# A change to a kernel

A Trainium2 kernel in raw Bass for eight cores. Each change is traced through the code before it is run; then its result is given, and at the end why.

## The inputs

From the reference program:

~~~python
kernel_name = 'mk_seq_preln_d1_jaxref_1024_5f565c'
def setup_inputs(seed: int = 0):
    np.random.seed(seed)
    _w = jnp.asarray
    def _L0_attn_setup():
        import jax, jax.numpy as jnp
        import numpy as np
        D_MODEL = 1024
        N_HEADS = 16
        DH = D_MODEL // N_HEADS
        B, T = (4, 2048)
        ROPE_BASE = 10000.0
        EPS = 1e-06
        def _rope(q, k, base=ROPE_BASE):
            half = q.shape[-1] // 2
            freqs = jnp.arange(half, dtype=q.dtype)
            inv_freq = base ** (-freqs / half)
            pos = jnp.arange(q.shape[2], dtype=q.dtype)
            ang = pos[:, None] * inv_freq[None, :]
            c = jnp.cos(ang)[None, None]
            s = jnp.sin(ang)[None, None]
            def rot(x):
                x1 = x[..., :half]
                x2 = x[..., half:2 * half]
                return jnp.concatenate([x1 * c - x2 * s, x1 * s + x2 * c], axis=-1)
            return (rot(q), rot(k))
        def _phi(x):
            return jax.nn.elu(x) + 1.0
        def _forward(x, Wq, Wk, Wv, Wo):
            Bx, Tx, D = x.shape
            H, dh = (N_HEADS, D // N_HEADS)
            q = (x @ Wq.T).reshape(Bx, Tx, H, dh).transpose(0, 2, 1, 3)
            k = (x @ Wk.T).reshape(Bx, Tx, H, dh).transpose(0, 2, 1, 3)
            v = (x @ Wv.T).reshape(Bx, Tx, H, dh).transpose(0, 2, 1, 3)
            q, k = _rope(q, k)
            q = _phi(q)
            k = _phi(k)
            qT = q.transpose(2, 0, 1, 3)
            kT = k.transpose(2, 0, 1, 3)
            vT = v.transpose(2, 0, 1, 3)
            def step(carry, qkv):
                K_sum, KV = carry
                q_t, k_t, v_t = qkv
                K_sum = K_sum + k_t
                KV = KV + k_t[..., :, None] * v_t[..., None, :]
                num = jnp.einsum('bhd,bhde->bhe', q_t, KV)
                den = jnp.maximum(jnp.einsum('bhd,bhd->bh', q_t, K_sum), EPS)
                return ((K_sum, KV), num / den[..., None])
            init = (jnp.zeros((Bx, H, dh), x.dtype), jnp.zeros((Bx, H, dh, dh), x.dtype))
            _, Y = jax.lax.scan(step, init, (qT, kT, vT))
            Y = Y.transpose(1, 0, 2, 3).reshape(Bx, Tx, D)
            return Y @ Wo.T
        key = jax.random.key(seed)
        kx, kq, kk, kv, ko = jax.random.split(key, 5)
        scale = 0.02
        return {'x': jax.random.normal(kx, (B, T, D_MODEL), jnp.float32), 'Wq': jax.random.normal(kq, (D_MODEL, D_MODEL), jnp.float32) * scale, 'Wk': jax.random.normal(kk, (D_MODEL, D_MODEL), jnp.float32) * scale, 'Wv': jax.random.normal(kv, (D_MODEL, D_MODEL), jnp.float32) * scale, 'Wo': jax.random.normal(ko, (D_MODEL, D_MODEL), jnp.float32) * scale}
    _L0_attn_in = _L0_attn_setup()
    def _L0_ffn_setup():
        import jax, jax.numpy as jnp
        import numpy as np
        key = jax.random.key(seed)
        kx, kw = jax.random.split(key)
        x = jax.random.normal(kx, (32, 4096, 1024), dtype=jnp.float32)
        weight = jax.random.normal(kw, (1024, 1024), dtype=jnp.float32) * 0.01
        return {'x': x, 'weight': weight}
    _L0_ffn_in = _L0_ffn_setup()
    _d = {
        "L0_attn_x": _L0_attn_in["x"],
        "L0_attn_Wq": _L0_attn_in["Wq"],
        "L0_attn_Wk": _L0_attn_in["Wk"],
        "L0_attn_Wv": _L0_attn_in["Wv"],
        "L0_attn_Wo": _L0_attn_in["Wo"],
        "L0_ffn_weight": _L0_ffn_in["weight"],
    }
    _x0 = _d["L0_attn_x"]
    _d["L0_attn_x"] = jax.random.normal(jax.random.fold_in(jax.random.key(seed), 1), (8, 4096, 1024), dtype=_x0.dtype)
    del _x0
    return _d
~~~

## The kernel

This version passes the check below. Parts that the changes do not touch are left out, as marked.

~~~python
import numpy as np
import ml_dtypes
import concourse.bass as bass
import concourse.mybir as mybir
from concourse.bass_utils import run_bass_kernel_spmd
from contextlib import ExitStack
F32 = mybir.dt.float32
BF16 = mybir.dt.bfloat16
AF = mybir.ActivationFunctionType
ALU = mybir.AluOpType
T_SEQ = 4096
D = 1024
H = 16
CH = 128
N = T_SEQ // CH
N_CORES = 8
EPS_LN = 1e-5
# ... lines 18 to 24 stand in the diff
def bank_of(h):
    return 2 * (h // 8) + h % 2, h // 2 % 4
V_FIRST = {2: 0, 0: 1, 1: 2}
def qk_done(c, half=1):
    return 2 * c + half + 1
def v_rank(c):
    return V_FIRST.get(c, c)
# ... lines 32 to 38 stand in the diff
SLOT7 = 130
def has(c):
    return 0 <= c < N
def build_program():
    nc = bass.Bass("TRN2", target_bir_lowering=False)
    x_d = nc.dram_tensor("x", [T_SEQ, D], F32, kind="ExternalInput").ap()
# ... lines 45 to 49 left out
    tabC_d = nc.dram_tensor("tabC", [128, N * 32], BF16, kind="ExternalInput").ap()
    tabS_d = nc.dram_tensor("tabS", [128, N * 64], BF16, kind="ExternalInput").ap()
    mask_d = nc.dram_tensor("mask", [128, 128], BF16, kind="ExternalInput").ap()
    ident_d = nc.dram_tensor("ident", [128, 128], BF16, kind="ExternalInput").ap()
    out_d = nc.dram_tensor("out", [T_SEQ, D], F32, kind="ExternalOutput").ap()
    with ExitStack() as es:
# ... lines 56 to 59 left out
        def sem(name):
            return es.enter_context(nc.semaphore(name))
        wq, wk, wv, wo, wf = [sb(n, [128, 8 * D]) for n in ("wq", "wk", "wv", "wo", "wf")]
        tabC = sb("tabC_s", [128, N * 32])
        tabS = sb("tabS_s", [128, N * 64])
        maskt = sb("mask_s", [128, 128])
        ident = sb("ident_s", [128, 128])
        xs = [sb(f"xs{i}", [128, D], F32) for i in range(NX)]
        xr = [sb(f"xr{i}", [128, D], F32) for i in range(NR)]
        ln1 = [sb(f"lnA{i}", [128, D]) for i in range(2)]
        ln1T = [sb(f"lnAT{i}", [128, 8, 128]) for i in range(4)]
# ... lines 71 to 76 left out
        kT = [sb(f"kT{i}", [128, 8, 128]) for i in range(2)]
# ... lines 78 to 85 left out
        warm = sb("warm", [128, 1], F32)
        bn = sb("bn", [128, 24], F32)
        mv = sb("mv", [128, 4], F32)
        lnv = sb("lnv", [128, 2], F32)
        rstd = sb("rstd", [128, 2], F32)
# ... lines 91 to 97 stand in the diff
        s_out = [sem(f"st_out{i}") for i in range(NR)]
        s_last = sem("st_last")
        d_1T, d_2T, d_qT, d_kT, d_YT = [[sem(f"d_{n}{i}") for i in range(2)]
                                        for n in ("1T", "2T", "qT", "kT", "YT")]
        p_T, p_q, p_k, p_v, p_wo, p_ff, p_A, p_Y, p_kv = [
            sem(f"p_{n}") for n in ("T", "q", "k", "v", "wo", "ff", "A", "Y", "kv")]
        a_T, a_sign, a_q, a_k, a_v, a_A, a_kvs, a_ex = [
            sem(f"a_{n}") for n in ("T", "sign", "q", "k", "v", "A", "kvs", "ex")]
        a_lnv, a_rstd, a_ln1, a_ln2 = [sem(f"a_{n}") for n in ("lnv", "rstd", "ln1", "ln2")]
        v_init, v_T, v_bn, v_aggr, v_nmr, v_den, v_y, v_clr, v_rope, v_phi, v_mask, v_res1, v_res2 = [
            sem(f"v_{n}") for n in ("init", "T", "bn", "aggr", "nmr", "den", "y", "clr", "rope",
                                    "phi", "mask", "res1", "res2")]
        block = es.enter_context(nc.Block())
        def slot(c):
            return 16 * (c // 2 + 1)
        def slot1(c):
            return 16 * ((c - 5) // 2 + 1)
        def slotq(c):
            return 16 * (c // 2)
        T_LN = {0: 0, 1: 1, 2: 2, 3: 3, 4: 8}
# ... lines 118 to 125 stand in the diff
            return xs[c % NX] if c >= N - 3 else xr[c % NR]
        def ln2_buf(c):
            return ln1[c % 2] if c >= N - 4 else ln2
        def ln2T_buf(c):
            return ln1T[c % 4] if c >= N - 4 else ln2T[c % 2]
# ... lines 131 to 137 left out
        def _(pe):
# ... lines 139 to 144 left out
            def transpose(n, src):
                if n >= 2:
                    pe.wait_ge(a_T, n)
                    pe.wait_ge(v_T, v_T_done(n))
                for half, dst in enumerate((bank(4), bank(5)) if n == 1 else (kva, kvb)):
                    for j in range(4):
                        k = 4 * half + j
                        m = pe.matmul(dst[:, j * 128:j * 128 + 128], src[:, k * 128:k * 128 + 128],
                                      ident[:], start=True, stop=True, skip_group_check=True)
# ... lines 154 to 161 left out
                pe.wait_ge(v_phi, unit(c, 1) + 1)
                transpose(T_K[c], phi[c % 3][:, D:2 * D])
            def first_slice(w, name, a, chunks, done):
                pe.wait_ge(s_w[name][a], 16)
                for c in chunks:
# ... lines 167 to 173 stand in the diff
                            pe.wait_ge(a_k, qk_done(c, half))
                        for k in (2 * a, 2 * a + 1):
                            m = pe.matmul(bank(2 * c + half), ln1T[c][:, k, :],
                                          w[:, k * D + half * 512:k * D + half * 512 + 512],
                                          start=(k == 0), stop=(k == 7), skip_group_check=True)
# ... lines 179 to 183 left out
            def scores_ready(c):
                if c < 2:
                    pe.wait_ge(a_T, T_K[c] + 1)
                else:
                    pe.wait_ge(d_qT[c % 2], slotq(c))
                    pe.wait_ge(d_kT[c % 2], slotq(c))
            def scores(c):
                for g in range(2):
                    for j in range(4):
                        a = 4 * g + j
                        for par in range(2):
                            rows = slice(64 * par, 64 * par + 64)
                            m = pe.matmul(
                                R[:, (2 * g + par) * 512 + j * 128:
                                  (2 * g + par) * 512 + j * 128 + 128],
                                kT[c % 2][rows, a, :], qT[c % 3][rows, a, :],
                                start=True, stop=True, skip_group_check=True)
                    m.then_inc(p_A, 1)
            def zero_state():
                pe.wait_ge(a_T, 9)
                pe.wait_ge(v_T, v_T_done(9))
# ... lines 205 to 208 left out
            def update_ready(c):
                if c > 0:
                    pe.wait_ge(a_kvs, 3 * c)
                    pe.wait_ge(v_clr, c)
                pe.wait_ge(v_phi, unit(c, 1) + 1)
            def update(c):
                va = vaug[c % NV]
                for a in range(8):
                    for par in range(2):
                        h = 2 * a + par
                        m = pe.matmul(kv_slot(a, par),
                                      phi[c % 3][:, D + h * 64:D + h * 64 + 64],
                                      va[:, h * 65:h * 65 + 65],
                                      start=False, stop=(c == N - 2), skip_group_check=True)
                m.then_inc(p_kv, 1)
# ... lines 224 to 233 left out
            def from_chunk(c):
                va = vaug[c % NV]
                for n, h in enumerate(Y_HEADS):
                    b, j = bank_of(h)
                    m = pe.matmul(y_cols(n), Asb[c % 2][:, (4 * b + j) * 128:(4 * b + j) * 128 + 128],
                                  va[:, h * 65:h * 65 + 65],
# ... lines 240 to 246 stand in the diff
                for half in range(2):
                    if free:
                        pe.wait_ge(free, first + half)
                    proj_half(b + half, YT[c % 4], wo, half, p_wo)
            def ffn(c, free=None, first=0):
                b = FF_BANK.get(c, 2)
                pe.wait_ge(d_2T[c % 2], slot(c))
                for half in range(2):
                    if free:
                        pe.wait_ge(free, first + half)
                    proj_half(b + half, ln2T_buf(c), wf, half, p_ff)
            def warm_up(n):
                for _ in range(n):
# ... lines 260 to 266 stand in the diff
            first_slice(wq, "wq", 0, (0,), p_q)
            ln_transpose(1)
            for a in (0, 1):
                first_slice(wq, "wq", a, (1,) if a == 0 else (0, 1), p_q)
            ln_transpose(2)
            for a in (0, 1):
                first_slice(wq, "wq", a, (2,), p_q)
            first_slice(wq, "wq", 2, (0, 1, 2), p_q)
# ... lines 275 to 281 stand in the diff
            for a in (1, 2):
                first_slice(wk, "wk", a, (0, 1, 2), p_k)
            pe.wait_ge(a_q, qk_done(3))
            q_transpose(0)
            first_slice(wk, "wk", 3, (0,), p_k)
# ... lines 287 to 289 left out
            proj_half(6, ln1T[3], wk, 0, p_k)
            first_slice(wv, "wv", 0, (0, 1, 2), p_v)
            proj_half(7, ln1T[3], wk, 1, p_k)
# ... lines 293 to 299 left out
            for half in range(2):
                pe.wait_ge(a_v, v_done(2, half))
                proj_half(4 + half, ln1T[3], wv, half, p_v)
# ... lines 303 to 307 left out
            pe.wait_ge(v_T, v_T_done(9))
            for half in range(2):
                pe.wait_ge(a_v, v_done(3, half))
                proj_half(4 + half, ln1T[0], wq, half, p_q)
# ... lines 312 to 315 left out
            update(0)
            pe.wait_ge(a_A, 4)
# ... lines 318 to 321 left out
            for half in range(2):
                pe.wait_ge(a_A, 4 + half + 1)
                proj_half(half, ln1T[0], wk, half, p_k)
            pe.wait_ge(v_y, 2 * (1))
            for half in range(2):
                proj_half(4 + half, ln1T[0], wv, half, p_v)
            update_ready(1)
            scores_ready(2)
            pe.wait_ge(a_A, 8)
            pe.wait_ge(a_k, qk_done(4))
            update(1)
# ... lines 333 to 338 left out
            for half in range(2):
                pe.wait_ge(a_A, 8 + half + 1)
                proj_half(half, ln1T[1], wq, half, p_q)
            pe.wait_ge(v_y, 2 * (2))
            for half in range(2):
                proj_half(4 + half, ln1T[1], wk, half, p_k)
            update_ready(2)
            scores_ready(3)
            pe.wait_ge(a_A, 12)
            pe.wait_ge(a_q, qk_done(5))
            update(2)
# ... lines 350 to 356 left out
            wo_proj(0, a_A, 13)
            pe.wait_ge(v_y, 2 * (3))
            for half in range(2):
                proj_half(4 + half, ln1T[1], wv, half, p_v)
            update_ready(3)
            scores_ready(4)
            pe.wait_ge(a_A, 16)
            pe.wait_ge(v_res1, 2)
            update(3)
# ... lines 366 to 370 left out
            for i in ITER:
                qb, kb = (0, 2) if i == I0 else (4, 0)
                pe.wait_ge(d_1T[i % 2], slot1(i))
                for half in range(2):
                    if i == I0:
                        pe.wait_ge(a_A, 4 * (i - 2) + half + 1)
                    else:
                        pe.wait_ge(v_y, 2 * (i - 2))
                    proj_half(qb + half, ln1T[i % 4], wq, half, p_q)
                for half in range(2):
                    if i == I0:
                        pe.wait_ge(a_A, 4 * (i - 2) + half + 3)
                    else:
                        pe.wait_ge(v_res1, 2 * (i - 6) + half + 1)
                    proj_half(kb + half, ln1T[i % 4], wk, half, p_k)
                if i == I0:
# ... lines 387 to 389 left out
                proj_half(4, ln1T[i % 4], wv, 0, p_v)
# ... lines 391 to 394 left out
                pe.wait_ge(a_A, 4 * (i - 1))
                if i > I0 + 1:
                    pe.wait_ge(v_res2, 2 * (i - 7))
                proj_half(5, ln1T[i % 4], wv, 1, p_v)
                pe.wait_ge(a_k, qk_done(i))
                update(i - 2)
                scores(i - 1)
                pe.wait_ge(a_v, v_done(i))
                from_state(i - 2)
                from_chunk(i - 2)
                wo_proj(i - 5, a_A, 4 * (i - 1) + 1)
                if i == I0 + 1:
                    pe.wait_ge(a_sign, WS)
# ... lines 408 to 427 stand in the diff
            pe.wait_ge(v_clr, N - 1)
# ... lines 429 to 443 stand in the diff
        def _(ve):
            n_bn = n_aggr = 0
            Ra = R[:, 4 * 512:6 * 512].rearrange("p (b w) -> p b w", w=512)
            Ra = Ra[:, :, 0:455].rearrange("p b (j e) -> p b j e", e=65)
            Rc = kvb[:, 0:130].rearrange("p (j e) -> p j e", e=65)
            def divide(c):
# ... lines 450 to 458 left out
                if c > 1:
                    ve.wait_ge(d_YT[c % 2], slot(c - 2))
# ... lines 461 to 471 left out
                if c < N - 1:
                    ve.wait_ge(v_y, 2 * c + 2)
                    ve.memset(kvb[:, 0:130], 0.0).then_inc(v_clr, 1)
            def ln_moments(c1, c2):
                nonlocal n_bn, n_aggr
                step = c1
                if has(c2):
                    ve.wait_ge(v_res1, 2 * (c2 + 1))
# ... lines 480 to 483 left out
                if has(c1):
                    if c1 < NR:
                        ve.wait_ge(s_x0[c1], 16)
# ... lines 487 to 501 left out
            def ln_bias(c1, c2):
                ve.wait_ge(v_aggr, n_aggr)
                ve.wait_ge(a_rstd, c1 + 1)
                if has(c1 - 1):
                    ve.wait_ge(a_ln1, c1)
                if has(c2 - 1):
                    ve.wait_ge(a_ln2, c2)
                ve.scalar_tensor_tensor(
                    out=nmr[:], in0=mv[:].rearrange("p (l s) -> p l s", s=2)[:, :, 0],
                    scalar=-1.0, in1=rstd[:], op0=ALU.mult,
                    op1=ALU.mult).then_inc(v_nmr, 1)
            def ln_stats(c1, c2):
                ln_moments(c1, c2)
                ln_bias(c1, c2)
# ... lines 516 to 520 left out
            def rope_products(c, part=0):
                own, turned = cols_of(c, part)
                t, r = qk[c % 3][:, own], rot[:, turned]
                swapped = t.rearrange("p (h x j) -> p h x j", x=2, j=32)[:, :, ::-1, :]
                u, heads = unit(c, part), H if c < 4 else 2 * H
                if u == 0:
# ... lines 527 to 534 stand in the diff
                    ve.wait_ge(a_k, qk_done(c))
                if c >= 4:
                    ve.wait_ge(v_phi, u)
                elif u >= 2:
                    ve.wait_ge(v_phi, u - 1)
                ve.tensor_tensor(
                    out=r.rearrange("p (h x j) -> p h x j", x=2, j=32), in0=swapped,
                    in1=tabS[:, c * 64:(c + 1) * 64].rearrange("p (x j) -> p x j", x=2)
# ... lines 543 to 545 left out
                ve.tensor_tensor(
                    out=t.rearrange("p (g j) -> p g j", j=32),
                    in0=t.rearrange("p (g j) -> p g j", j=32),
                    in1=tabC[:, c * 32:(c + 1) * 32].unsqueeze(1)
                    .broadcast_to([128, 2 * heads, 32]),
                    op=ALU.mult).then_inc(v_rope, 1)
            def rope_parts(c, part=0):
                own, turned = cols_of(c, part)
                t, r, u = qk[c % 3][:, own], rot[:, turned], unit(c, part)
                ve.wait_ge(v_rope, 5 * u + 2)
                ve.tensor_tensor(out=r, in0=r, in1=t, op=ALU.add).then_inc(v_rope, 1)
                ve.wait_ge(v_rope, 5 * u + 3)
                ve.tensor_scalar(out=t, in0=r, scalar1=0.0, scalar2=None,
                                 op0=ALU.min).then_inc(v_rope, 1)
                ve.wait_ge(v_rope, 5 * u + 4)
                ve.tensor_scalar(out=r, in0=r, scalar1=0.0, scalar2=None,
                                 op0=ALU.max).then_inc(v_rope, 1)
            def rope(c):
                rope_products(c)
                rope_parts(c)
            def feature(c, part=0):
                own, turned = cols_of(c, part)
                u = unit(c, part)
                ve.wait_ge(a_ex, u + 1)
                ve.wait_ge(v_rope, 5 * u + 5)
                if c >= 5:
                    ve.wait_ge(p_kv, c - 2)
                    ve.wait_ge(d_qT[(c - 3) % 2], slotq(c - 3))
                    ve.wait_ge(d_kT[(c - 3) % 2], slotq(c - 3))
                elif c == 4 or (c == 3 and part == 1):
                    ve.wait_ge(p_kv, c - 2)
                    ve.wait_ge(p_T, 2 * (T_K[c - 3] + 1))
                elif c == 3:
                    ve.wait_ge(p_T, 2 * (T_Q[0] + 1))
                ve.tensor_tensor(out=phi[c % 3][:, own], in0=rot[:, turned],
                                 in1=qk[c % 3][:, own], op=ALU.add).then_inc(v_phi, 1)
            def causal(c):
                if c == 0:
                    ve.wait_ge(s_t["mask"], 16)
                ve.wait_ge(a_A, 4 * (c + 1))
                av = Asb[c % 2][:].rearrange("p (h t) -> p h t", t=128)
                ve.tensor_tensor(out=av, in0=av,
                                 in1=maskt[:].unsqueeze(1).broadcast_to([128, H, 128]),
                                 op=ALU.mult).then_inc(v_mask, 1)
            def t_evict(n, dst):
                ve.wait_ge(p_T, 2 * n + 2)
                src = bank(5) if n == 1 else kvb
                ve.tensor_copy(out=dst[:, 4:8, :],
                               in_=src.rearrange("p (k t) -> p k t", t=128)).then_inc(v_T, 1)
# ... lines 595 to 602 left out
            def residual1(c):
                if NR <= c < N - 3:
                    ve.wait_ge(s_r[c % NR], 16 * (c // NR))
                for half in range(2):
                    cs = slice(half * 512, (half + 1) * 512)
                    ve.wait_ge(p_wo, 2 * c + half + 1)
                    ve.tensor_tensor(out=x_buf(c)[:, cs], in0=bank(WO_BANK.get(c, 0) + half),
                                     in1=x_buf(c)[:, cs], op=ALU.add).then_inc(v_res1, 1)
            def residual2(c):
                ve.wait_ge(a_ln2, c + 1)
                for half in range(2):
                    cs = slice(half * 512, (half + 1) * 512)
                    ve.wait_ge(p_ff, 2 * c + half + 1)
                    ve.tensor_tensor(out=x_buf(c)[:, cs], in0=bank(FF_BANK.get(c, 2) + half),
# ... lines 617 to 629 stand in the diff
            rope_products(1, 0)
            feature(0, 0)
            rope_parts(1, 0)
            rope_products(2, 0)
            feature(1, 0)
            rope_parts(2, 0)
            rope_products(3, 0)
            feature(2, 0)
            rope_parts(3, 0)
            rope_products(0, 1)
            feature(3, 0)
            rope_parts(0, 1)
            rope_products(1, 1)
            feature(0, 1)
            rope_parts(1, 1)
            rope_products(2, 1)
            feature(1, 1)
            ln_moments(4, -1)
            rope_parts(2, 1)
            ln_bias(4, -1)
# ... lines 650 to 672 stand in the diff
            for i in ITER:
                ln_stats(i + 1, i - 6)
                rope(i)
                divide(i - 2)
                causal(i - 1)
                residual1(i - 5)
                feature(i)
                if has(i - 7):
# ... lines 681 to 699 stand in the diff
            ln_stats(N + 6, N - 1)
            for c in range(N - 4, N):
                residual2(c)
        @block.scalar
        def _(ac):
            n_aggr = 0
            def ln_rstd(c1, c2):
                nonlocal n_aggr
                step = c1
                n_aggr += has(c1) + has(c2)
                ac.wait_ge(v_aggr, n_aggr)
                if step > 0:
                    ac.wait_ge(v_nmr, step)
                ac.activation(lnv[:], mv[:].rearrange("p (l s) -> p l s", s=2)[:, :, 1],
                              AF.Ln, bias=epsc[:]).then_inc(a_lnv, 1)
                ac.wait_ge(a_lnv, step + 1)
                if has(c1 - 1):
                    ac.wait_ge(a_ln1, c1)
                if has(c2 - 1):
                    ac.wait_ge(a_ln2, c2)
                ac.activation(rstd[:], lnv[:], AF.Exp, scale=-0.5).then_inc(a_rstd, 1)
            def ln_first(c):
                ac.wait_ge(v_nmr, c + 1)
                if 2 <= c < 7:
                    ac.wait_ge(p_T, 2 * (T_LN[c - 2] + 1))
                elif c >= 7:
                    ac.wait_ge(d_1T[c % 2], slot1(c - 2))
                ac.activation(ln1[c % 2][:], x_first(c)[:], AF.Identity, bias=nmr[:, 0:1],
                              scale=rstd[:, 0:1]).then_inc(a_ln1, 1)
            def ln_second(c):
                ac.wait_ge(v_nmr, c + 8)
                if 0 < c < N - 4:
                    ac.wait_ge(d_2T[(c - 1) % 2], slot(c - 1))
                elif c >= N - 2:
                    ac.wait_ge(d_2T[c % 2], slot(c - 2))
                elif c >= N - 4:
                    ac.wait_ge(d_1T[c % 2], slot1(c + 2))
                ac.activation(ln2_buf(c)[:], x_buf(c)[:], AF.Identity, bias=nmr[:, 1:2],
                              scale=rstd[:, 1:2]).then_inc(a_ln2, 1)
            def t_evict_all(n, dst):
                ac.wait_ge(p_T, 2 * n + 2)
                ac.copy(dst[:], R[:, 6 * 512:8 * 512]
                        .rearrange("p (k t) -> p k t", t=128)).then_inc(a_T, 1)
            def t_evict(n, dst):
                ac.wait_ge(p_T, 2 * n + 1)
                src = bank(4) if n == 1 else kva
                ac.copy(dst[:, 0:4, :],
                        src.rearrange("p (k t) -> p k t", t=128)).then_inc(a_T, 1)
# ... lines 748 to 754 left out
            def evict_k(c, b):
                if has(c - 3):
                    ac.wait_ge(v_phi, unit(c - 3, 1) + 1)
                for half in range(2):
# ... lines 759 to 769 stand in the diff
                                                     e=64)).then_inc(a_v, 1)
            def exponent(c, part=0):
                u = unit(c, part)
                own = slice(part * D, (part + 1) * D) if c < 4 else slice(0, 2 * D)
                ac.wait_ge(v_rope, 5 * u + 4)
                ac.activation(qk[c % 3][:, own], qk[c % 3][:, own], AF.Exp).then_inc(a_ex, 1)
            def state(c):
# ... lines 777 to 780 left out
                ac.copy(KV[:, 0:455], kva[:, 0:455]).then_inc(a_kvs, 1)
            def state_last(c):
                ac.wait_ge(v_clr, c)
                for par in range(2):
                    rows = slice(64 * par, 64 * par + 64)
                    ac.copy(KVs[c % 2][rows, 455 + 65 * par:520 + 65 * par],
                            kvb[rows, SLOT7:SLOT7 + 65]).then_inc(a_kvs, 1)
            def evict_A(c):
                if has(c - 2):
                    ac.wait_ge(p_Y, c - 1)
                for g in range(2):
                    ac.wait_ge(p_A, 2 * c + g + 1)
                    for b in (2 * g, 2 * g + 1):
                        ac.copy(Asb[c % 2][:, b * 512:(b + 1) * 512], bank(b)).then_inc(a_A, 1)
            def sign(a):
                ac.wait_ge(s_w["wf"][a], 16)
                cols = slice(a * 2 * D, (a + 1) * 2 * D)
                ac.sign(wf[:, cols], wf[:, cols]).then_inc(a_sign, 1)
            ac.wait_ge(v_init, 1)
# ... lines 800 to 807 stand in the diff
            ln_first(2)
            t_evict(2, ln1T[2])
            ln_rstd(3, -1)
            ln_first(3)
            t_evict(3, ln1T[3])
            for c in range(P0):
                evict_q(c, 2 * c)
            exponent(0, 0)
            exponent(1, 0)
            evict_q(3, 6)
            exponent(2, 0)
            t_evict_all(4, qT[0])
            evict_k(0, 0)
            t_evict_all(5, qT[1])
            evict_k(1, 2)
            exponent(3, 0)
            evict_k(2, 4)
# ... lines 825 to 862 stand in the diff
            exponent(5)
            sign(1)
            state_last(4)
# ... lines 866 to 877 stand in the diff
                if i < N - 1:
                    ln_second(i - 6)
                if i == I0:
                    sign(2)
# ... lines 882 to 893 stand in the diff
                ln_second(c)
        @block.gpsimd
        def _(gp):
            def load_w(dst, src, name, a):
                gp.dma_start(out=dst[:, a * 2 * D:(a + 1) * 2 * D].rearrange("p (k o) -> p k o", k=2),
                             in_=src[a * 256:(a + 1) * 256, :]
                             .rearrange("(k p) o -> p k o", p=128)).then_inc(s_w[name][a], 16)
            def load_x(c):
                if c >= NR + NX:
# ... lines 903 to 908 stand in the diff
                             in_=x_d[c * 128:(c + 1) * 128, :]).then_inc(s_r[c % NR], 16)
            def store(c):
                gp.wait_ge(v_res2, 2 * (c + 1))
                gp.dma_start(out=out_d[c * 128:(c + 1) * 128, :],
# ... lines 913 to 918 stand in the diff
                load_w(wv, wv_d, "wv", a)
            load_x(4)
            load_w(wv, wv_d, "wv", 3)
            load_x(5)
# ... lines 923 to 935 stand in the diff
                    gp.wait_ge(d_kT[(i - 1) % 2], slotq(i - 1))
                if has(i - 8):
                    store(i - 8)
                if has(i + 3):
                    load_x(i + 3)
                if NR <= i - 4 < N - 3:
                    load_r(i - 4)
            for j in range(NR):
                gp.wait_ge(s_out[j], 16 * (N // NR - 1))
        @block.sync
        def _(sy):
            def transpose_q(c):
                sy.wait_ge(v_phi, unit(c, 0) + 1)
                if c == 3:
                    sy.wait_ge(p_A, 2)
                elif has(c - 3):
                    sy.wait_ge(p_Y, c - 2)
                sy.dma_start_transpose(qT[c % 3][:], phi[c % 3][:, 0:D]).then_inc(d_qT[c % 2], 16)
            def transpose_k(c):
                sy.wait_ge(v_phi, unit(c, 1) + 1)
                sy.wait_ge(p_A, 2 * (c - 1))
                sy.dma_start_transpose(kT[c % 2][:],
                                       phi[c % 3][:, D:2 * D]).then_inc(d_kT[c % 2], 16)
            def transpose_qk(c):
                transpose_q(c)
                transpose_k(c)
            def transpose_y(c):
                sy.wait_ge(v_y, 2 * (c + 1))
# ... lines 964 to 977 stand in the diff
            def transpose_ln1(c):
                sy.wait_ge(a_ln1, c + 1)
                sy.wait_ge(p_v, max(2 * P0, 2 * (c - 3)))
                sy.dma_start_transpose(ln1T[c % 4][:], ln1[c % 2][:]).then_inc(d_1T[c % 2], 16)
            def transpose_ln2(c):
                sy.wait_ge(a_ln2, c + 1)
                if has(c - 2) and c < N - 4:
                    sy.wait_ge(p_ff, 2 * (c - 1))
# ... lines 986 to 1011 stand in the diff
            transpose_ln2(N - 4)
            transpose_y(N - 1)
            for c in (N - 3, N - 2, N - 1):
                transpose_ln2(c)
            for c in range(N - NR, N - 1):
                sy.wait_ge(v_res2, 2 * (c + 1))
                sy.dma_start(out=out_d[c * 128:(c + 1) * 128, :],
                             in_=x_buf(c)[:]).then_inc(s_last, 16)
            for half in range(2):
                cs = slice(half * 512, (half + 1) * 512)
                sy.wait_ge(v_res2, 2 * (N - 1) + half + 1)
                sy.dma_start(out=out_d[(N - 1) * 128:N * 128, cs],
                             in_=x_buf(N - 1)[:, cs]).then_inc(s_last, 16)
            sy.wait_ge(s_last, 16 * (NR + 1))
    return nc
def _host_tables():
# ... lines 1028 to 1033 left out
    mask = (np.arange(128)[:, None] <= np.arange(128)[None, :]).astype(np.float64)
    bf = ml_dtypes.bfloat16
    return C.astype(bf), SS.astype(bf), mask.astype(bf), np.eye(128).astype(bf)
def kernel(L0_attn_x, L0_attn_Wq, L0_attn_Wk, L0_attn_Wv, L0_attn_Wo, L0_ffn_weight):
# ... lines 1038 to 1044 left out
    tabC, tabS, mask, ident = _host_tables()
    nc = build_program()
    in_maps = []
    for core in range(N_CORES):
        in_maps.append({
            "x": np.ascontiguousarray(x[core]),
            "wqT": wqT, "wkT": wkT, "wvT": wvT, "woT": woT, "wfT": wfT,
            "tabC": tabC, "tabS": tabS, "mask": mask, "ident": ident,
# ... lines 1053 to 1056 left out
~~~

## The check

Each version is built for the chip and then run in the instruction-level simulator with its race detector on. The run must end, and the outputs must be finite and agree with the reference within bounds. A version can fail by a data race, a semaphore race, a deadlock, NaN or inf, wrong values, a read of memory that it has not written, or a refusal by the build. The simulator fills memory that was never written with NaN and refuses most reads of bytes that still belong to an earlier tile. The race detector takes semaphore waits and drains, with what follows from them, as order. Queue order serves between TensorE's matmuls and transposes, except in the row-tile case below; on another engine it does not order a compute instruction's write after an earlier compute instruction's read, whatever the distance. It also counts as data races, when nothing orders them, two engines on one PSUM bank and 32-partition quadrant, reads included; two matmuls from different row tiles of one tiling mode into one bank and quadrant; and two Pool instructions in which different Q7 cores both read or both write the same 16 partitions, the cores being counted from each operand's start partition. A wait on an engine's compute instruction covers its earlier compute instructions. Most reads of SBUF or PSUM bytes last written under another tensor's name are refused, padding included.

## Change 1, to the kernel above

~~~diff
--- before.py
+++ after.py
@@ -18,7 +18,7 @@
 EPS_DEN = 1e-6
 P0 = 3
 I0 = 6
-TE = 4
+TE, TF = 4, 10
 WS = 4
 NX, NR = 3, 4
 NV = 5
@@ -32,7 +32,7 @@
 def v_done(c, half=1):
     return qk_done(v_rank(c), half)
 def v_T_done(n):
-    return min(n, 4) + (n > 8)
+    return max(0, min(n, 4) - 1) + (n > 8)
 def unit(c, part):
     return c + 4 * part if c < 4 else c + 4
 Y_HEADS = [2 * a for a in range(7)] + [2 * a + 1 for a in range(7)] + [14, 15]
@@ -91,7 +91,7 @@
         nmr = sb("nmr", [128, 2], F32)
         R = ps("R", [128, 8 * 512])
         s_w = {n: [sem(f"ld_{n}{a}") for a in range(WS)] for n in ("wq", "wk", "wv", "wo", "wf")}
-        s_t = {n: sem(f"ld_{n}") for n in ("tabC0", "tabS0", "tabC", "tabS", "mask", "ident")}
+        s_t = {n: sem(f"ld_{n}") for n in ("tabC0", "tabS0", "tabC1", "tabS1", "tabC2", "tabS2", "mask", "ident")}
         s_x0 = [sem(f"ld_x0{i}") for i in range(NR)]
         s_x = [sem(f"ld_x{i}") for i in range(NX)]
         s_r = [sem(f"ld_r{i}") for i in range(NR)]
@@ -118,8 +118,8 @@
         T_Q = {0: 4, 1: 5}
         T_K = {0: 6, 1: 7}
         ITER = range(I0, N)
-        WO_BANK = {N - 3: 0, N - 2: 4, N - 1: 0}
-        FF_BANK = {N - 7: 4, N - 6: 2, N - 5: 2, N - 4: 2, N - 3: 4, N - 2: 6, N - 1: 0}
+        WO_BANK = {N - 4: 4, N - 2: 4, N - 1: 2}
+        FF_BANK = {N - 5: 0, N - 4: 0, N - 3: 4, N - 2: 6, N - 1: 2}
         def x_first(c):
             return xr[c] if c < NR else xs[c % NX]
         def x_buf(c):
@@ -167,7 +167,7 @@
                     for half in range(2):
                         if name == "wq" and a == 0:
                             pe.wait_ge(a_T, c + 1)
-                            pe.wait_ge(v_T, c + 1)
+                            pe.wait_ge(v_T, v_T_done(c + 1))
                         elif name == "wk" and a == 0:
                             pe.wait_ge(a_q, qk_done(c, half))
                         elif name == "wv" and a == 0:
@@ -240,7 +240,6 @@
                                   start=(c == 0 and n in (0, 7)), stop=(n in (6, 13)),
                                   skip_group_check=True)
                 m.then_inc(p_Y, 1)
-            pe.wait_ge(s_t["ident"], 16)
             def wo_proj(c, free=None, first=0):
                 b = WO_BANK.get(c, 0)
                 pe.wait_ge(d_YT[c % 2], slot(c))
@@ -260,7 +259,7 @@
                     pe.matmul(bank(3), KVs[0][:, 0:128], KVs[0][:, 0:512],
                               start=True, stop=True, skip_group_check=True)
             pe.wait_ge(v_init, 1)
-            warm_up(14)
+            warm_up(18)
             pe.wait_ge(s_t["ident"], 16)
             ln_transpose(0)
             warm_up(5)
@@ -275,7 +274,7 @@
             ln_transpose(3)
             first_slice(wq, "wq", 3, (0, 1, 2), p_q)
             pe.wait_ge(a_T, 4)
-            pe.wait_ge(v_T, 4)
+            pe.wait_ge(v_T, v_T_done(4))
             proj_half(6, ln1T[3], wq, 0, p_q)
             first_slice(wk, "wk", 0, (0, 1, 2), p_k)
             proj_half(7, ln1T[3], wq, 1, p_q)
@@ -408,20 +407,21 @@
                 if has(i - 7):
                     ffn(i - 7, a_A, 4 * (i - 1) + 3)
             wo_proj(N - 5, v_res1, 2 * (N - 6) + 1)
+            ffn(N - 7, v_res2, 2 * (N - 8) + 1)
             pe.wait_ge(v_y, 2 * (N - 2))
-            ffn(N - 7)
+            wo_proj(N - 4)
             update_ready(N - 2)
             scores_ready(N - 1)
             pe.wait_ge(v_mask, N - 1)
-            update(N - 2)
             pe.wait_ge(a_A, 4 * (N - 1))
             pe.wait_ge(v_res1, 2 * (N - 4))
-            pe.wait_ge(v_res2, 2 * (N - 7))
+            pe.wait_ge(v_res2, 2 * (N - 6))
+            update(N - 2)
             scores(N - 1)
-            pe.wait_ge(v_res2, 2 * (N - 6))
+            pe.wait_ge(v_res1, 2 * (N - 3))
             from_state(N - 2)
             from_chunk(N - 2)
-            wo_proj(N - 4, a_A, 4 * (N - 1) + 1)
+            wo_proj(N - 3, a_A, 4 * (N - 1) + 1)
             ffn(N - 6, a_A, 4 * (N - 1) + 3)
             pe.wait_ge(v_y, 2 * (N - 1))
             pe.wait_ge(a_kvs, 3 * (N - 1))
@@ -429,15 +429,12 @@
             pe.wait_ge(v_mask, N)
             from_state(N - 1)
             from_chunk(N - 1)
-            wo_proj(N - 3, v_res1, 2 * (N - 4) + 1)
-            ffn(N - 5, v_res2, 2 * (N - 6) + 1)
+            ffn(N - 5, v_res1, 2 * (N - 3) + 1)
             pe.wait_ge(v_y, 2 * N)
             wo_proj(N - 2)
-            wo_proj(N - 1, v_res1, 2 * (N - 3) + 1)
+            wo_proj(N - 1, v_res2, 2 * (N - 6) + 1)
             ffn(N - 4, v_res2, 2 * (N - 5) + 1)
             ffn(N - 3, v_res1, 2 * (N - 2) + 1)
-            pe.wait_ge(a_kvs, 3 * (N - 1))
-            pe.wait_ge(v_clr, N - 1)
             ffn(N - 2)
             ffn(N - 1, v_res1, 2 * (N - 1) + 1)
         @block.vector
@@ -527,8 +524,11 @@
                     ve.wait_ge(s_t["tabC0"], 16)
                     ve.wait_ge(s_t["tabS0"], 16)
                 if c == TE:
-                    ve.wait_ge(s_t["tabC"], 16)
-                    ve.wait_ge(s_t["tabS"], 16)
+                    ve.wait_ge(s_t["tabC1"], 16)
+                    ve.wait_ge(s_t["tabS1"], 16)
+                if c == TF:
+                    ve.wait_ge(s_t["tabC2"], 16)
+                    ve.wait_ge(s_t["tabS2"], 16)
                 if part == 0:
                     ve.wait_ge(a_q, qk_done(c))
                 if part == 1 or c >= 4:
@@ -617,13 +617,10 @@
                                      in1=x_buf(c)[:, cs], op=ALU.add).then_inc(v_res2, 1)
             ln_stats(0, -1)
             ln_stats(1, -1)
-            t_evict(0, ln1T[0])
-            ln_moments(2, -1)
             t_evict(1, ln1T[1])
-            ln_bias(2, -1)
-            ln_moments(3, -1)
+            ln_stats(2, -1)
             t_evict(2, ln1T[2])
-            ln_bias(3, -1)
+            ln_stats(3, -1)
             t_evict(3, ln1T[3])
             rope_products(0, 0)
             rope_parts(0, 0)
@@ -650,23 +647,23 @@
             rope_products(3, 1)
             feature(2, 1)
             rope_parts(3, 1)
+            t_evict(8, ln1T[0])
             ln_moments(5, -1)
-            t_evict(8, ln1T[0])
-            ln_bias(5, -1)
             causal(0)
             feature(3, 1)
+            ln_bias(5, -1)
             divide(0)
             causal(1)
+            rope(4)
+            divide(1)
+            feature(4)
+            causal(2)
             ln_stats(6, -1)
-            rope_products(4)
-            divide(1)
-            causal(2)
-            rope_parts(4)
-            feature(4)
             divide(2)
             residual1(0)
+            rope_products(5)
             causal(3)
-            rope(5)
+            rope_parts(5)
             divide(3)
             feature(5)
             causal(4)
@@ -681,19 +678,17 @@
                     residual2(i - 7)
             ln_stats(N + 1, N - 6)
             residual1(N - 5)
+            ln_stats(N + 2, N - 5)
             residual2(N - 7)
-            ln_stats(N + 2, N - 5)
+            residual1(N - 4)
             divide(N - 2)
             causal(N - 1)
-            residual1(N - 4)
-            ln_moments(N + 3, N - 4)
+            residual1(N - 3)
+            ln_stats(N + 3, N - 4)
+            divide(N - 1)
             residual2(N - 6)
-            ln_bias(N + 3, N - 4)
-            divide(N - 1)
-            residual1(N - 3)
-            ln_moments(N + 4, N - 3)
+            ln_stats(N + 4, N - 3)
             residual2(N - 5)
-            ln_bias(N + 4, N - 3)
             residual1(N - 2)
             ln_stats(N + 5, N - 2)
             residual1(N - 1)
@@ -759,11 +754,11 @@
                     ac.wait_ge(p_k, 2 * c + half + 1)
                     ac.copy(qk[c % 3][:, D + half * 512:D + half * 512 + 512],
                             bank(b + half)).then_inc(a_k, 1)
-            def evict_v(c, b):
+            def evict_v(c, b, halves=(0, 1)):
                 vv = vaug[c % NV][:].rearrange("p (h e) -> p h e", e=65)
                 if has(c - NV):
                     ac.wait_ge(p_Y, c - NV + 1)
-                for half in range(2):
+                for half in halves:
                     ac.wait_ge(p_v, 2 * v_rank(c) + half + 1)
                     ac.copy(vv[:, half * 8:half * 8 + 8, 0:64],
                             bank(b + half).rearrange("p (h e) -> p h e",
@@ -800,8 +795,8 @@
             ac.activation(warm[:], epsc[:], AF.Ln)
             ln_rstd(0, -1)
             ln_first(0)
+            t_evict_all(0, ln1T[0])
             ln_rstd(1, -1)
-            t_evict(0, ln1T[0])
             ln_first(1)
             t_evict(1, ln1T[1])
             ln_rstd(2, -1)
@@ -825,38 +820,39 @@
             exponent(0, 1)
             exponent(1, 1)
             evict_k(3, 6)
+            t_evict_all(6, kT[0])
             ln_rstd(4, -1)
             exponent(2, 1)
-            t_evict_all(6, kT[0])
-            ln_first(4)
             evict_v(2, 4)
             t_evict_all(7, kT[1])
+            ln_first(4)
             evict_v(0, 0)
             evict_v(1, 2)
+            evict_v(3, 4, (0,))
+            t_evict(8, ln1T[0])
+            evict_v(3, 4, (1,))
             exponent(3, 1)
-            t_evict(8, ln1T[0])
-            evict_v(3, 4)
+            evict_A(0)
             ln_rstd(5, -1)
-            evict_A(0)
-            ln_first(5)
             evict_q(4, 4)
             evict_A(1)
+            ln_first(5)
             state(1)
             evict_k(4, 0)
             state_last(1)
-            ln_rstd(6, -1)
-            ln_first(6)
             evict_v(4, 4)
             evict_A(2)
             state(2)
+            exponent(4)
             evict_q(5, 0)
             state_last(2)
-            exponent(4)
+            ln_rstd(6, -1)
             evict_k(5, 4)
+            ln_first(6)
             evict_A(3)
             state(3)
+            sign(0)
             state_last(3)
-            sign(0)
             evict_v(5, 4)
             evict_A(4)
             state(4)
@@ -866,12 +862,12 @@
             for i in ITER:
                 evict_q(i, 0 if i == I0 else 4)
                 ln_rstd(i + 1, i - 6)
-                evict_k(i, 2 if i == I0 else 0)
                 if has(i + 1):
                     ln_first(i + 1)
-                evict_v(i, 4)
+                evict_k(i, 2 if i == I0 else 0)
                 if i == N - 1:
                     ln_second(i - 6)
+                evict_v(i, 4)
                 evict_A(i - 1)
                 exponent(i)
                 state(i - 1)
@@ -882,12 +878,11 @@
                 state_last(i - 1)
                 if i == I0:
                     sign(3)
-            ln_rstd(N + 1, N - 6)
-            ln_second(N - 6)
+            for c in (N - 6, N - 5):
+                ln_rstd(c + 7, c)
+                ln_second(c)
             evict_A(N - 1)
             state(N - 1)
-            ln_rstd(N + 2, N - 5)
-            ln_second(N - 5)
             state_last(N - 1)
             for c in (N - 4, N - 3, N - 2, N - 1):
                 ln_rstd(c + 7, c)
@@ -903,6 +898,9 @@
                     gp.wait_ge(a_ln1, c - 2)
                 gp.dma_start(out=xs[c % NX][:],
                              in_=x_d[c * 128:(c + 1) * 128, :]).then_inc(s_x[c % NX], 16)
+            def load_first(c):
+                gp.dma_start(out=xr[c][:],
+                             in_=x_d[c * 128:(c + 1) * 128, :]).then_inc(s_x0[c], 16)
             def load_r(c):
                 gp.wait_ge(s_out[c % NR], 16 * (c // NR))
                 gp.dma_start(out=xr[c % NR][:],
@@ -913,6 +911,8 @@
                              in_=x_buf(c)[:]).then_inc(s_out[c % NR], 16)
             for a in range(WS):
                 load_w(wq, wq_d, "wq", a)
+                if a < 3:
+                    load_first(a + 1)
             for a in range(WS):
                 load_w(wk, wk_d, "wk", a)
             for a in range(WS - 1):
@@ -923,13 +923,14 @@
             for a in range(WS):
                 load_w(wo, wo_d, "wo", a)
             load_x(6)
+            gp.wait_ge(d_kT[0], slotq(2))
             for a in range(2):
                 load_w(wf, wf_d, "wf", a)
-            gp.wait_ge(d_kT[0], slotq(2))
+            gp.wait_ge(d_kT[1], slotq(3))
+            load_x(7)
             load_w(wf, wf_d, "wf", 2)
-            load_x(7)
+            gp.wait_ge(d_kT[0], slotq(4))
             load_w(wf, wf_d, "wf", 3)
-            gp.wait_ge(d_kT[1], slotq(3))
             load_x(8)
             for i in range(I0, N + 4):
                 if i < N:
@@ -964,14 +965,8 @@
                 if has(c - 4):
                     sy.wait_ge(p_wo, 2 * (c - 3))
                 sy.dma_start_transpose(YT[c % 4][:], Ysb[c % 2][:]).then_inc(d_YT[c % 2], 16)
-            def load_first(c):
-                sy.dma_start(out=xr[c][:],
-                             in_=x_d[c * 128:(c + 1) * 128, :]).then_inc(s_x0[c], 16)
-            load_first(0)
+            sy.dma_start(out=xr[0][:], in_=x_d[0:128, :]).then_inc(s_x0[0], 16)
             sy.dma_start(out=ident[:], in_=ident_d).then_inc(s_t["ident"], 16)
-            load_first(1)
-            load_first(2)
-            load_first(3)
             sy.dma_start(out=tabC[:, 0:TE * 32], in_=tabC_d[:, 0:TE * 32]).then_inc(s_t["tabC0"], 16)
             sy.dma_start(out=tabS[:, 0:TE * 64], in_=tabS_d[:, 0:TE * 64]).then_inc(s_t["tabS0"], 16)
             sy.dma_start(out=maskt[:], in_=mask_d).then_inc(s_t["mask"], 16)
@@ -986,26 +981,36 @@
                 elif c >= N - 4:
                     sy.wait_ge(p_v, 2 * (c + 1))
                 sy.dma_start_transpose(ln2T_buf(c)[:], ln2_buf(c)[:]).then_inc(d_2T[c % 2], 16)
+            def load_tables(a, b, n):
+                sy.dma_start(out=tabC[:, a * 32:b * 32],
+                             in_=tabC_d[:, a * 32:b * 32]).then_inc(s_t["tabC" + n], 16)
+                sy.dma_start(out=tabS[:, a * 64:b * 64],
+                             in_=tabS_d[:, a * 64:b * 64]).then_inc(s_t["tabS" + n], 16)
             transpose_q(2)
             sy.wait_ge(v_phi, unit(0, 1) + 1)
-            sy.dma_start(out=tabC[:, TE * 32:], in_=tabC_d[:, TE * 32:]).then_inc(s_t["tabC"], 16)
-            sy.dma_start(out=tabS[:, TE * 64:], in_=tabS_d[:, TE * 64:]).then_inc(s_t["tabS"], 16)
+            load_tables(TE, TF, "1")
+            transpose_k(2)
             transpose_ln1(5)
-            transpose_k(2)
             transpose_qk(3)
             transpose_y(0)
+            transpose_qk(4)
+            transpose_y(1)
             transpose_ln1(6)
-            transpose_y(1)
-            transpose_qk(4)
             transpose_y(2)
             transpose_qk(5)
             transpose_y(3)
             for i in ITER:
                 if has(i + 1):
                     transpose_ln1(i + 1)
-                transpose_y(i - 2)
-                transpose_ln2(i - 6)
+                if i == N - 1:
+                    transpose_ln2(i - 6)
+                    transpose_y(i - 2)
+                else:
+                    transpose_y(i - 2)
+                    transpose_ln2(i - 6)
                 transpose_qk(i)
+                if i == I0 + 1:
+                    load_tables(TF, N, "2")
             transpose_ln2(N - 6)
             transpose_ln2(N - 5)
             transpose_y(N - 2)
~~~

### Trace

1. The diff in order.
   - `TF = 10` is added; `v_T_done` loses one count.
   - Semaphores: tabC/tabS become tabC1/S1 and tabC2/S2.
   - `WO_BANK` and `FF_BANK` change for the last chunks.
   - `first_slice` and the wait before `proj_half(6)` use `v_T_done`. One ident wait goes; `warm_up` becomes 18.
   - The PE tail is reordered over banks 0-7, with new v_res1/v_res2 thresholds.
   - Vector: a new table wait, `t_evict(0)` gone, head and tail reordered.
   - Scalar: `t_evict_all(0)`, `evict_v` halves, a new order in head, loop and tail.
   - GpSimd loads xr[1..3] and reorders the wf loads and `load_x(7)`.
   - Sync: table loads in two parts, a new transpose order.

2. v_T counts. The Vector evictions are now n = 1, 2, 3, 8. `max(0, min(n,4)-1) + (n>8)` gives 0, 0, 1, 2, 3 for n = 0..4, 3 for n = 5..8, and 4 for n = 9. Each equals the Vector evictions below n. Does transpose 2 overwrite banks 6,7 too soon? `t_evict_all(0)` takes both banks on Scalar after p_T>=2, and transpose 2 waits a_T>=2. `first_slice` chunk 0 waits a_T>=1, which covers all of ln1T[0]; chunk 1 waits a_T>=2 and v_T>=1; chunk 2 waits 3 and 2 before writing banks 4,5, where transpose 1 lay. `proj_half(6, ...)` waits a_T>=4, v_T>=3. All covered.

3. Ident. The wait before `ln_transpose(0)` remains, and only `warm_up` runs earlier; it writes bank 3 from KVs after v_init. Who fills xr[1..3]? GpSimd does, incrementing s_x0[1..3], on which `ln_moments` waits. Sync fills xr[0]. These loads wait for nothing.

4. Tables. Columns 4..9 signal tabC1/S1 and are waited for at c == 4; columns 10..31 signal tabC2/S2 and are waited for at c == 10. The second load is issued in Sync's i = 7 trip, which needs nothing from chunk 10. No column is uncovered.

5. First stretch. Vector runs `ln_stats(2)` after `t_evict(1)`; Scalar reaches `ln_rstd(2)` after its own `t_evict(1)`. `t_evict(2)` needs `ln_first(2)`, which needs v_nmr>=3, already given. `t_evict_all(6)` needs v_phi>=5, from `feature(0, 1)`, before `ln_moments(4)`. `ln_first(4)` now follows `t_evict_all(7)`; transpose 7 precedes transpose 8, its only PE consumer. `evict_v(3, 4, (0,))` needs p_v>=7 and the PE waits only a_v>=1 for it; the a_v order over the halves is unchanged.

6. Can Vector hang in `t_evict(8)` or `feature(3, 1)`? Transpose 8 needs a_T>=8 and a_ln1>=5, both earlier on Scalar. `exponent(3, 1)` needs v_rope>=39, from `rope_parts(3, 1)`, ahead of `t_evict(8)`. `feature(3, 1)` needs p_kv>=1; the printed PE lines put update(0) before `a_A, 4`. The lines around it are left out and unchanged. `ln_bias(5)` needs `ln_rstd(5)`, behind `evict_A(0)`, which needs no later Vector work.

7. Chunks 4 and 5. `rope(4)` needs a_k>=10; k4 waits a_A 5 and 6, and `evict_k(4, 0)` precedes `state_last(1)`. `divide(1)` needs p_Y>=2, with v_mask>=2 from causal(1) earlier. `feature(4)` needs a_ex>=9: `exponent(4)` follows `state(2)`, which follows scores(2) and update(1), and v_rope 44 comes before divide(1). Does causal(2), now after `feature(4)`, starve it? Only from_chunk(2) needs v_mask 3. `ln_rstd(6)` sits behind `state_last(2)`, v_clr>=2 from divide(1). `ln_first(6)` needs v_nmr 7, given before divide(2). The chain runs.

8. Sync: `transpose_qk(4)` before `transpose_y(1)` needs v_phi>=9, p_Y>=2, p_A>=6, all without divide(3), the first user of d_YT[1]. y(0) is still earlier, for divide(2). `transpose_ln1(6)` needs `ln_first(6)`, independent of y(2). GpSimd: `load_x(7)` needs a_ln1>=5; wf3 needs d_kT[0]>=32 from `transpose_k(4)`. sign(0) needs wf0, released by d_kT[0]>=16; sign(3) comes at the end of i = 6. No cycle.

9. Loop. `ln_first(i+1)` before `evict_k(i)` needs v_nmr>=i+2, produced by Vector at the top of trip i from a_rstd and a_ln2>=i-6. For i = 6, d_1T[1]>=16 comes from transpose_ln1(5). For i = 18, slot1(17) is the transpose of chunk 17, issued in trip 16. For i = 31, `ln_second(25)` needs v_nmr>=33 and d_2T[0]>=slot(24), both done; Sync's `transpose_ln2(25)` before y(29) needs p_ff>=48, and y(29) is first used by wo_proj(29).

10. Tail banks, PE order.
    - wo(27), banks 0,1, v_res1 53/54 frees residual1(26).
    - ffn(25), banks 2,3, v_res2 49/50 frees residual2(24).
    - wo(28), banks 4,5, v_y>=60 frees divide(29).
    - scores(31), banks 0-3: v_res1>=56 frees 0,1 and v_res2>=52 frees 2,3.
    - from_state(30), banks 4,5: v_res1>=58 frees residual1(28).
    - wo(29), a_A 125/126; ffn(26), a_A 127/128.
    - chunk 31's Y: v_y>=62.
    - ffn(27), banks 0,1: v_res1 59/60.
    - wo(30), banks 4,5: v_y>=64.
    - wo(31), banks 2,3: v_res2 53/54, the readers of ffn(26).
    - ffn(28), banks 0,1: v_res2 55/56. ffn(29), banks 4,5: v_res1 61/62.
    - ffn(31), banks 2,3: v_res1 63/64.

11. ffn(30) takes banks 6,7, and its two waits went. The PE already waited a_kvs>=93 and v_clr>=31 before from_state(31); divide(31)'s read of kvb is covered by v_y>=64. Engine readers must be kept off a bank by semaphores, as the Trainium skill's PSUM page says; these waits do it.

12. Tail progress. Vector: ln(33,26), res1(27), ln(34,27), res2(25), res1(28), divide(30), causal(31), res1(29), ln(35,28), divide(31), res2(26), ln(36,29), res2(27), res1(30). Scalar finishes ln_second(27) before evict_A(31); it needs v_nmr 35 and d_2T[0] slot(26), whose transpose needs p_ff>=50. `ln_rstd(35)` lies behind state_last(31), v_clr>=31 from divide(30), earlier on Vector. residual1(28) needs load_r(28), behind store(24), v_res2>=50, already met. transpose_ln2(27) needs p_ff>=52, ffn(25), before any wait on divide(30). p_wo and p_ff still count chunks in order.

13. Data-race check of shared SBUF: nmr is rewritten only after a_ln1 and a_ln2; rot after v_phi; ln1[0] for chunk 28 after d_1T[0] slot1(30). Lines 480 to 483, 487 to 501 and 777 to 780 are left out and unchanged, so they do not tell against it.

14. Every followed suspicion closed. The riskiest new access is ffn(30) over banks 6,7 without its own waits, closed by the earlier `a_kvs, 3 * (N - 1)`, `v_clr, N - 1` and `v_y, 2 * N`. The forecast is that the version passes, with residual risk in slot or wait lines that are not printed.

Verdict before the run: it passes the check (chance of passing: 88 in 100).

### Result

The version failed with a semaphore race.

~~~text
SemaphoreRace: SP (I-9431) increments semaphore 147:d_2T1 from 224 to 240 and is not ordered after PE (I-5327)'s wait for it >= 224, which can be met by SP (I-9419) (incremented it to 224) and also by this update: on hardware the wait may pass after either.
~~~

## Trying a fix

PE's wait for `d_2T1` >= 224 is `slot(27)` in `ffn(N - 5)`. SP's update from 224 to 240 is `transpose_ln2(29)`, which waits only for `a_ln2` >= 30 and `p_v` >= 60. Before the change, `residual2(N - 5)`, waiting for `p_ff` 56, stood ahead of `ln_bias(N + 4, N - 3)`, so `ln_second(29)` followed `ffn(27)`. The change put `ln_stats(N + 4, N - 3)` ahead of that residual and broke the chain. Nor does `ln_second(29)` wait for transpose 27: its wait is on `d_1T`. The 240 update must be ordered after the wait or after the increments it counted. An SP wait for `slot(c - 2)` supplies the second and keeps the new Vector order. Chunks 28, 30 and 31 already get this order through the `d_2T` waits of `ln_second`.

~~~diff
--- before.py
+++ after.py
@@ -981,4 +981,5 @@
                 elif c >= N - 4:
                     sy.wait_ge(p_v, 2 * (c + 1))
+                    sy.wait_ge(d_2T[c % 2], slot(c - 2))
                 sy.dma_start_transpose(ln2T_buf(c)[:], ln2_buf(c)[:]).then_inc(d_2T[c % 2], 16)
             def load_tables(a, b, n):
~~~

For chunk 29 SP now waits for `d_2T[1]` >= 224, so the increments to 240 follow all those that PE's wait counts. Transpose 27 was issued earlier on SP and needs nothing from transpose 29, so the wait adds no cycle. For chunks 28, 30 and 31 it waits for 224, 240 and 240, all issued earlier. The new waits are followed only by ordered updates. The remaining risk is a second race in the reordered head or tail that this one hid. Chance of passing: 86 in 100.

The patched version passed the check.

The run confirms that an SP wait for `slot(c - 2)` closes the race; nothing ran on a chip. This cures the fault and keeps change 1's Vector order. Chunk 29's transpose can no longer be in flight with chunk 27's; for 28, 30 and 31 the wait adds no order. "waits only for" overlooks `transpose_y(31)`, ahead on SP, with `v_y` 64 and `p_wo` 56; neither reaches `ffn(27)`. A wait in `ln_second(29)` would also serve.

## Why change 1 failed

The rule is the settled one for waits of at least a count: a later increment is safe when it follows the wait or the increments that the wait counted. SP issues transposes without waiting for their completion, so its queue gave neither. Before the change the `p_ff` wait of `residual2(N - 5)` gave the first. A chip could be harmed: the Trainium skill's DMA page says two DMAs in flight on one semaphore can meet a wait before the first has landed, so `ffn(27)` could read stale ln2T (not run).

The trace in hindsight. Step 12 stopped short. It lists "ln(36,29), res2(27)" rightly and tests only whether the tail progresses; step 13 closes the data buffers and never asks about the `d_2T` counts. Neither asks whether moving `residual2(N - 5)` behind the whole of `ln_stats(N + 4, N - 3)` costs ordering. The removed lines, with `residual2(N - 5)` between `ln_moments(N + 4, N - 3)` and `ln_bias(N + 4, N - 3)`, showed that the `p_ff` wait had gone with the move.

A pass over each parity of chunks 28 to 31 would have found the hole. The increment for 28 follows the landing of 26, through the wait in `ln_second(27)`. Those for 30 and 31 follow 28 and 29 by the `c >= N - 2` arm. Only 29 had no wait on 27, which the patched version supplies on SP.

Step 14's "Every followed suspicion closed" was true only of those followed. Its riskiest access, ffn(30) on banks 6 and 7, was not the fault. The bank thresholds in step 10 recount correctly.

To carry over. When a reorder moves an operation across the producer of a later DMA on a shared semaphore, check that this DMA's increment still follows either the landing of the previous one or the consumer's wait, separately for each parity and each arm of the tail.
